# A change to a kernel

A Trainium2 kernel in Tile. Each change is traced through the code before it is run; then its result is given, and at the end why.

## The kernel

This version passes the check below. Parts that the changes do not touch are left out, as marked.

~~~python
from contextlib import ExitStack
from functools import partial
import concourse.bass as bass
import concourse.tile as tile
from concourse import mybir
from concourse.ap import dram_disjoint_views
from concourse.masks import make_identity
from concourse._compat import with_exitstack
F32 = mybir.dt.float32
I32 = mybir.dt.int32
BF16 = mybir.dt.bfloat16
U32 = mybir.dt.uint32
AF = mybir.ActivationFunctionType
ALU = mybir.AluOpType
AX = mybir.AxisListType
PSUM = bass.MemoryType.PSUM
P = 128
BIG = 3.0e38
LN_EPS = 1e-5
ATTN_EPS = 1.1920928955078125e-07
@with_exitstack
def macaron_kernel(
# ... lines 23 to 39 left out
):
    nc = tc.nc
    B, N, D = x.shape
    E = wexp.shape[1]
    WROW = wexp.shape[2]
    HD = 16
    H = D // HD
    NT = N // P
    NC = D // P
    NS = ws1.shape[1] // P
    TB = 512
    TPB = TB // P
    NB = N // TB
    NG = 4
    EPG = E // NG
    T = B * N
    K = 2
    RB = 256
    NR = RB // P
    CAP = T + P
    DR = D + 8
    SKIP = 1 << 24
    HT = TPB
    VL = 8
    N1 = ((T - N) * K - E * (RB - 1)) // RB // VL * VL
    N2 = -(-((K * T - E) // P + E - NR * N1) // VL) * VL
    NBLK = N1 + N2 // NR
    NBH = -(-max(N1, N2 + 1) // VL) * VL
    MB = T // P
    USUAL = (K * T) // RB + E // NR // 2 + 1
    GC = P // HT
    const = ctx.enter_context(tc.tile_pool(name="const", bufs=1))
    wp = ctx.enter_context(tc.tile_pool(name="weights", bufs=1))
    xpool = ctx.enter_context(tc.tile_pool(name="xres", bufs=4))
    big = ctx.enter_context(tc.tile_pool(name="big", bufs=3))
    mid = ctx.enter_context(tc.tile_pool(name="mid", bufs=3))
    rp = ctx.enter_context(tc.tile_pool(name="route", bufs=1))
    ps_h = ctx.enter_context(tc.tile_pool(name="ps_h", bufs=2, space=PSUM))
    ps_y = ctx.enter_context(tc.tile_pool(name="ps_y", bufs=2, space=PSUM))
    ps_m = ctx.enter_context(tc.tile_pool(name="ps_m", bufs=2, space=PSUM))
# ... lines 80 to 85 left out
    ys_v = ys_d.rearrange("(k b p j) d -> k b p j d", k=K, b=B, p=P)
    xk_d = [tc.dram_tile([P, NT, D], F32, name=f"xk_{b}") for b in range(B)]
    xt_d = [tc.dram_tile([NB, P, NC, TB], F32, name=f"xt_{b}") for b in range(B)]
    def load_x(b, src, pieces=1):
        xt = xpool.tile([P, NT, D], F32, tag="x", name=f"x_{b}")
        n = NT // pieces
        for i in range(pieces):
            nc.sync.dma_start(
                out=xt[:, i * n : (i + 1) * n, :], in_=src[:, i * n : (i + 1) * n, :]
            )
        return xt
    xs = {0: load_x(0, x_v[0], 4)}
    ws1_sb = wp.tile([P, NC, NS * P], F32, name="ws1_sb")
    ws3_sb = wp.tile([P, NC, NS * P], F32, name="ws3_sb")
    ws2_sb = wp.tile([P, NS, D], F32, name="ws2_sb")
    nc.sync.dma_start(out=ws1_sb[:], in_=ws1.rearrange("(c p) i -> p c i", p=P))
    nc.sync.dma_start(out=ws3_sb[:], in_=ws3.rearrange("(c p) i -> p c i", p=P))
    gwT = wp.tile([P, NC, GC], F32, name="gwT")
    nc.vector.memset(gwT[:], 0.0)
    nc.sync.dma_start(out=gwT[:, :, 0:E], in_=gate_wT.rearrange("(c p) e -> p c e", p=P))
    bc = const.tile([P, 2 * NS], F32, name="bc")
    nc.sync.dma_start(out=bc[:], in_=bcol)
    nc.sync.dma_start(out=ws2_sb[:], in_=ws2.rearrange("(s p) d -> p s d", p=P))
    xs[1] = load_x(1, x_v[1], 2)
    gb = const.tile([P, E], F32, name="gb")
    nc.sync.dma_start(out=gb[:], in_=gate_b.partition_broadcast(P))
    hb2 = const.tile([P, D], F32, name="hb2")
    nc.sync.dma_start(out=hb2[:], in_=bs2.partition_broadcast(P))
    nc.vector.tensor_scalar(hb2[:], hb2[:], 0.5, None, ALU.mult)
    bpj = const.tile([P, D], F32, name="bpj")
    nc.sync.dma_start(out=bpj[:], in_=b_proj.partition_broadcast(P))
    wall = wp.tile([P, E, WROW], F32, name="wall")
    wqk_sb = wp.tile([P, NC, 2 * D], F32, name="wqk_sb")
    wv_sb = wp.tile([P, NC, D], F32, name="wv_sb")
    wproj_sb = wp.tile([P, NC, D], F32, name="wproj_sb")
    def load_late_weights():
        for g in range(4):
            es = slice(g * E // 4, (g + 1) * E // 4)
            nc.sync.dma_start(out=wall[:, es, :], in_=wexp[:, es, :])
        nc.sync.dma_start(out=wqk_sb[:], in_=w_qkT.rearrange("(c p) f -> p c f", p=P))
        nc.sync.dma_start(out=wv_sb[:], in_=w_v.rearrange("(c p) f -> p c f", p=P))
        nc.sync.dma_start(out=wproj_sb[:], in_=w_projT.rearrange("(c p) f -> p c f", p=P))
    ident = const.tile([P, P], F32, name="ident")
    make_identity(nc, ident[:])
    eps_ln = const.tile([P, 1], F32, name="eps_ln")
    nc.gpsimd.memset(eps_ln[:], LN_EPS)
    early = rp.tile([P, 1], F32, tag="rstd", name="early", bufs=2)
    nc.scalar.activation(early[:], eps_ln[:], AF.Sqrt)
    def ramp(n, first, step, name):
        t = const.tile([P, n], F32, name=name)
        nc.gpsimd.iota(
            t[:], pattern=[[step, n]], base=first, channel_multiplier=0,
            allow_small_or_imprecise_dtypes=True,
        )
        return t
# ... lines 141 to 144 left out
    before = const.tile([P, NG, NG], F32, name="before")
# ... lines 146 to 150 left out
    headmask = const.tile([P, P // HD, HD], F32, name="headmask")
# ... lines 152 to 160 left out
    mask2d = headmask.rearrange("p h d -> p (h d)")
    ones = const.tile([P, P], F32, name="ones")
    nc.gpsimd.memset(ones[:], 1.0)
    ones_c = const.tile([P, P], BF16, name="ones_c")
    nc.gpsimd.memset(ones_c[:], 1.0)
    nlow = const.tile([P, P], BF16, name="nlow")
# ... lines 167 to 169 left out
        base=0, channel_multiplier=1,
    )
    scanm = const.tile([P, E, NT], F32, name="scanm")
    nc.gpsimd.memset(scanm[:], 1.0)
    nc.gpsimd.memset(scanm[:, :, 0:1], 0.0)
    def half(tag, shape, name, dtype=F32):
        bufs = {"xn": 8, "xnT": 6, "k": 2}[tag]
        return big.tile(shape, dtype, tag=tag, name=name, bufs=bufs)
    def layernorm(xt, name, res, width, parts=1):
        n = NT // parts
        for part in range(parts):
            mv = rp.tile([P, n, 2], F32, tag="mv", name=f"mv_{name}_{part}", bufs=2)
            for t in range(n):
                st = rp.tile([P, 6], F32, tag="st", name=f"st_{name}_{part}_{t}", bufs=4)
                nc.vector.bn_stats(out=st[:], in_=xt[:, part * n + t, :])
                nc.vector.bn_aggr(out=mv[:, t, :], in_=st[:])
                if t % 2:
                    yield
            rstd = rp.tile([P, n], F32, tag="rstd", name=f"rstd_{name}_{part}", bufs=2)
            nc.scalar.activation(rstd[:], mv[:, :, 1], AF.Sqrt, bias=eps_ln[:])
            nc.vector.reciprocal(rstd[:], rstd[:])
            nmr = rp.tile([P, n], F32, tag="nmr", name=f"nmr_{name}_{part}", bufs=2)
            nc.vector.scalar_tensor_tensor(
                nmr[:], mv[:, :, 0], -1.0, rstd[:], ALU.mult, ALU.mult
            )
            for i in range(n):
                h, t = divmod(part * n + i, HT)
                if t == 0:
                    res.append(half("xn", [P, HT, width], f"xn_{name}_{h}"))
                nc.scalar.activation(
                    res[h][:, t, 0:D], xt[:, part * n + i, :], AF.Identity,
                    bias=nmr[:, i : i + 1], scale=rstd[:, i : i + 1],
                )
                if t == HT - 1:
                    yield
    def transposed(xns, name, res):
        for nb, xn in enumerate(xns):
            xnT = half("xnT", [P, NC, TB], f"xnT_{name}_{nb}")
            for c in range(NC):
                pt = ps_m.tile([P, TPB, P], F32, tag="m", name=f"pt_{name}_{nb}_{c}")
                for t in range(TPB):
                    nc.tensor.transpose(
                        pt[:, t, :], xn[:, t, c * P : (c + 1) * P], ident[:]
                    )
                nc.scalar.copy(xnT[:, c, :], pt.rearrange("p t n -> p (t n)"))
            res.append(xnT)
            yield
    def tile_of(halves, c, j):
        return halves[j // HT][:, c, (j % HT) * P : (j % HT + 1) * P]
    def pick_first_max(vals, n, name, oh):
        mx = rp.tile([P, NT], F32, tag="mx", name=f"mx_{name}")
# ... lines 221 to 231 left out
    def new_base(which):
        base = rp.tile([P, E], F32, tag="base", name=f"base_{which}", bufs=2)
        nc.gpsimd.tensor_copy(base[:], eoff[:])
        return base
    def route(base, which, b, xns, xnT, fine=False):
        name = f"{which}_{b}"
        pgT = ps_m.tile([P, NB, P], F32, tag="m", name=f"pgT_{name}")
        for nb in range(NB):
# ... lines 240 to 246 left out
        gT = mid.tile([P, NB, P], F32, tag="hb", name=f"gT_{name}", bufs=2)
        nc.scalar.copy(gT[:], pgT[:])
        yield
        pgs = ps_m.tile([P, NT, GC], F32, tag="m", name=f"pg_{name}")
        for nb in range(NB):
# ... lines 252 to 256 left out
        sm = rp.tile([P, NT], F32, tag="sm", name=f"sm_{name}")
        pr = rp.tile([P, NT, E], F32, tag="pr", name=f"pr_{name}")
# ... lines 259 to 263 left out
        nc.vector.tensor_reduce(sm[:], pr[:], axis=AX.X, op=ALU.add)
# ... lines 265 to 269 left out
        sc = rp.tile([P, NT, E], F32, tag="sc", name=f"sc_{name}")
# ... lines 271 to 273 left out
        pairs = sc.rearrange("p j (q two) -> p (j q) two", two=2)
        npair = NT * E // 2
        hi = rp.tile([P, npair], F32, tag="hi", name=f"hi_{name}")
        lo = rp.tile([P, npair], F32, tag="lo", name=f"lo_{name}")
# ... lines 278 to 281 left out
        gs = rp.tile([P, NT, NG], F32, tag="gs", name=f"gs_{name}")
        g2 = rp.tile([P, NT * NG], F32, tag="g2", name=f"g2_{name}")
        l2 = rp.tile([P, NT * NG], F32, tag="l2", name=f"l2_{name}")
# ... lines 285 to 291 left out
        cg = rp.tile([P, NT, NG, NG], F32, tag="cum", name=f"cg_{name}")
# ... lines 293 to 299 left out
        won = rp.tile([P, NT, NG], F32, tag="won", name=f"won_{name}")
        lost = rp.tile([P, NT, NG], F32, tag="lost", name=f"lost_{name}")
# ... lines 302 to 314 left out
        oh = rp.tile([P, NT, K, E], F32, tag="oh", name=f"oh_{name}")
        rest = rp.tile([P, NT, E], F32, tag="sel", name=f"rest_{name}")
# ... lines 317 to 320 left out
        sel = rp.tile([P, E, NT], BF16, tag="sel", name=f"sel_{name}")
        cum = rp.tile([P, E, NT], BF16, tag="cum", name=f"cum_{name}")
# ... lines 323 to 331 left out
        pr_ = ps_m.tile([P, E * NT + E], F32, tag="m", name=f"prk_{name}")
# ... lines 333 to 344 left out
        tmp2 = rp.tile([P, NT, K, E], F32, tag="tmp", name=f"tmpw_{name}")
# ... lines 346 to 348 left out
        cw = rp.tile([P, NT, K], F32, tag="cw", name=f"cw_{name}", bufs=2)
        nc.vector.tensor_reduce(cw[:], tmp2[:], axis=AX.X, op=ALU.add)
        rk = rp.tile([P, E, NT], F32, tag="sc", name=f"rk_{name}")
# ... lines 352 to 356 left out
        tmp = rp.tile([P, NT, K, E], F32, tag="tmp", name=f"tmp_{name}")
# ... lines 358 to 362 left out
        row = rp.tile([P, NT, K], F32, tag="row", name=f"row_{name}")
        nc.vector.tensor_reduce(row[:], tmp[:], axis=AX.X, op=ALU.add)
        rowi = rp.tile([P, NT, K], I32, tag="rowi", name=f"rowi_{name}", bufs=2)
# ... lines 366 to 393 left out
    def counts(base, name, unit):
        cnt = rp.tile([1, E], F32, tag="cnt", name=f"cnt_{name}", bufs=2)
        nc.vector.tensor_tensor(cnt[:], base[0:1, :], eoff[0:1, :], ALU.subtract)
        nc.vector.tensor_scalar(cnt[:], cnt[:], 1.0 / unit, None, ALU.mult)
        return cnt
    def whole(cnt, name, op):
        more = half("xn", [1, E, MB], f"more_{name}")
        nc.vector.tensor_tensor(
            more[:], cnt[:].unsqueeze(2).to_broadcast([1, E, MB]),
            iblk[0:1, 0:MB].unsqueeze(1).to_broadcast([1, E, MB]), op,
        )
        nblk = rp.tile([1, E], F32, tag="nb", name=f"nb_{name}")
        nc.vector.tensor_reduce(nblk[:], more[:], axis=AX.X, op=ALU.add)
        return nblk
    def listed(nblk, off, name, res, unit):
        end = rp.tile([1, E], F32, tag="end", name=f"end_{name}")
        nc.vector.tensor_tensor_scan(end[:], ones[0:1, 0:E], nblk[:], 0.0, ALU.mult, ALU.add)
        after = half("xn", [1, NBH, E], f"after_{name}", BF16)
# ... lines 412 to 420 left out
        if off is not None:
            step = rp.tile([1, E], F32, tag="step", name=f"step_{name}")
# ... lines 423 to 441 left out
        rmap = rp.tile([1, NBH], I32, tag="rmap", name=f"rmap_{name}", bufs=2)
        nc.vector.tensor_copy(rmap[:], rv)
        nc.vector.tensor_scalar(ev, ev, float(E - 1), None, ALU.min)
        emap = rp.tile([1, NBH], I32, tag="emap", name=f"emap_{name}", bufs=2)
# ... lines 446 to 448 left out
    def first_map(base, which):
        name = f"{which}a"
        cnt = counts(base, name, RB)
        nc.vector.tensor_scalar(cnt[:], cnt[:], -1.0, None, ALU.add)
        nblk = whole(cnt, name, ALU.is_ge)
        maps = []
        for _ in listed(nblk, None, name, maps, RB):
            pass
        end = rp.tile([1, E], F32, tag="done", name=f"done_{name}", bufs=2)
        nc.vector.tensor_tensor_scan(end[:], ones[0:1, 0:E], nblk[:], 0.0, ALU.mult, ALU.add)
        nc.vector.tensor_tensor(end[:], end[:], nblk[:], ALU.subtract)
        nc.vector.tensor_scalar(end[:], end[:], -1.0, float(N1), ALU.mult, ALU.add)
        nc.vector.tensor_scalar(end[:], end[:], 0.0, None, ALU.max)
        nc.vector.tensor_tensor(end[:], end[:], nblk[:], ALU.min)
        nc.vector.tensor_scalar(end[:], end[:], float(NR), None, ALU.mult)
        fill = half("xn", [P, DR], f"fill_{which}")
        nc.gpsimd.memset(fill[:], 0.0)
        nc.gpsimd.memset(fill[:, D : D + 1], float(SKIP))
        return maps, end, fill
    def second_map(base, which, maps, done):
        name = f"{which}b"
        last = rp.tile([1, E], I32, tag="last", name=f"last_{which}")
        nc.vector.tensor_copy(last[:], base[0:1, :])
        nblk = whole(counts(base, name, P), name, ALU.is_gt)
        nc.vector.tensor_tensor(nblk[:], nblk[:], done[:], ALU.subtract)
        yield last
        yield from listed(nblk, done, name, maps, P)
# ... lines 476 to 490 left out
        for _ in range(7):
# ... lines 492 to 494 left out
        last = next(other)
        yield
        fills = fill_up(last, fill)
        live = True
# ... lines 499 to 504 left out
    def blocks(maps, which, steps, between):
        ENG = mybir.EngineType
        W2 = 2 * NC * P + 2
        evals, rvals = {}, {}
        xg, b2c, wc, at, xgT, hh = {}, {}, {}, {}, {}, {}
# ... lines 510 to 527 left out
        def begins(i):
            return i % VL == 0 if i < N1 else (i - N1) % (VL // NR) == 0
        def rows(i):
            xg[i] = mid.tile([P, NR, DR], F32, tag="u1", name=f"xg_{which}_{i}", bufs=4)
# ... lines 532 to 542 left out
        def bias(i):
            if i < N1:
                b2c[i] = mid.tile([P, 1, D], F32, tag="b2c", name=f"b2c_{which}_{i}", bufs=4)
            else:
                b2c[i] = half("xn", [P, NR, D], f"b2c_{which}_{i}")
            for s, e in enumerate(evals[i]):
                nc.sync.dma_start(
                    out=b2c[i][:, s, :], in_=be2[bass.ds(e, 1), :].to_broadcast([P, D])
                )
        def weights(i):
            if i < N1:
                wc[i] = big.tile([P, 1, W2], F32, tag="wc", name=f"wc_{which}_{i}", bufs=3)
            else:
                wc[i] = half("xn", [P, NR, W2], f"wc_{which}_{i}")
            for s, e in enumerate(evals[i]):
                copy = nc.scalar.copy if s else nc.vector.tensor_copy
                copy(wc[i][:, s : s + 1, :], wall[:, bass.ds(e, 1), 0:W2])
        def transpose(i):
            pt = ps_m.tile([P, NC, RB], F32, tag="m", name=f"pxg_{which}_{i}")
            for s in range(NR):
                for c in range(NC):
                    nc.tensor.transpose(
                        pt[:, c, s * P : (s + 1) * P], xg[i][:, s, c * P : (c + 1) * P],
                        ident[:],
                    )
            xgT[i] = mid.tile([P, NC, RB], F32, tag="u2", name=f"xgT_{which}_{i}", bufs=3)
            nc.scalar.copy(xgT[i][:], pt[:])
            at[i] = mid.tile([P, NR, 2], F32, tag="at", name=f"at_{which}_{i}", bufs=6)
            nc.vector.tensor_copy(at[i][:, :, 0:1].bitcast(I32), xg[i][:, :, D : D + 1])
            nc.vector.tensor_copy(at[i][:, :, 1:2], xg[i][:, :, D + 1 : D + 2])
            xg.pop(i)
        def first(i):
            p1 = ps_h.tile([P, RB], F32, tag="p1", name=f"q1_{which}_{i}")
            p3 = ps_h.tile([P, RB], F32, tag="p3", name=f"q3_{which}_{i}")
# ... lines 577 to 586 left out
            h = mid.tile([P, RB], F32, tag="hb", name=f"hb_{which}_{i}", bufs=2)
# ... lines 588 to 593 left out
        def second(i):
            py = ps_y.tile([P, NR, D], F32, tag="y", name=f"qy_{which}_{i}")
            yo = mid.tile([P, NR, D], F32, tag="u3", name=f"yo_{which}_{i}", bufs=4)
# ... lines 597 to 619 left out
        AHEAD = 4
        BIAS = 2
# ... lines 622 to 663 left out
    def shared_units(xt, xnT, name):
        for nb in range(NB):
            nc.vector.tensor_tensor(
                xt[:, nb * HT : (nb + 1) * HT, :], xt[:, nb * HT : (nb + 1) * HT, :],
                hb2[:].unsqueeze(1).to_broadcast([P, HT, D]), ALU.add,
            )
            hs = []
            for s in range(NS):
                p1 = ps_h.tile([P, TB], F32, tag="p1", name=f"p1_{name}_{nb}_{s}")
                p3 = ps_h.tile([P, TB], F32, tag="p3", name=f"p3_{name}_{nb}_{s}")
                for pt, w in ((p1, ws1_sb), (p3, ws3_sb)):
                    for c in range(NC):
                        nc.tensor.matmul(
                            pt[:], w[:, c, s * P : (s + 1) * P], xnT[nb][:, c, :],
                            start=(c == 0), stop=(c == NC - 1),
                        )
                h = mid.tile([P, TB], F32, tag="u2", name=f"hs_{name}_{nb}_{s}", bufs=3)
                nc.scalar.activation(h[:], p1[:], AF.Silu, bias=bc[:, s : s + 1])
                nc.vector.scalar_tensor_tensor(
                    h[:], p3[:], bc[:, NS + s : NS + s + 1], h[:], ALU.add, ALU.mult
                )
                hs.append(h)
                yield
            for t0 in range(0, TPB, 2):
                py = ps_y.tile([P, 2, D], F32, tag="y", name=f"py_{name}_{nb}_{t0}")
                for t in (t0, t0 + 1):
                    for s in range(NS):
                        nc.tensor.matmul(
                            py[:, t - t0, :], hs[s][:, t * P : (t + 1) * P], ws2_sb[:, s, :],
                            start=(s == 0), stop=(s == NS - 1),
                        )
                j = nb * TPB + t0
                nc.vector.scalar_tensor_tensor(
                    xt[:, j : j + 2, :], py[:], 0.5, xt[:, j : j + 2, :], ALU.mult, ALU.add
                )
                yield
    def combine(which, b, xt):
        for j in range(0, NT, 2):
            for k in range(K):
                y = mid.tile([P, 2, D], F32, tag="u1", name=f"y_{which}_{b}_{j}_{k}", bufs=4)
                nc.sync.dma_start(out=y[:], in_=ys_v[k, b, :, j : j + 2, :])
                nc.vector.tensor_tensor(
                    xt[:, j : j + 2, :], xt[:, j : j + 2, :], y[:], ALU.add
                )
            yield
    def attention(b, xt, axn, axnT):
        kh, qh = [], []
        ks = mid.tile([P, NB, D], F32, tag="u3", name=f"ks_{b}", bufs=4)
        pgs = [
            ps_h.tile([P, D], F32, tag="p3", name=f"pgs_{b}_{c}") for c in range(NC)
        ]
        nc.vector.tensor_tensor(
            xt[:], xt[:], bpj[:].unsqueeze(1).to_broadcast([P, NT, D]), ALU.add
        )
        for j in range(NT):
            nb, t = divmod(j, HT)
            if t == 0:
                kh.append(half("k", [P, HT, D], f"k_{b}_{nb}"))
                qh.append(half("xn", [P, HT, D], f"q_{b}_{nb}"))
            pk = ps_h.tile([P, 2, D], F32, tag="p1", name=f"pk_{b}_{j}")
            for c in range(NC):
                nc.tensor.matmul(
                    pk.rearrange("p k d -> p (k d)"), tile_of(axnT, c, j), wqk_sb[:, c, :],
                    start=(c == 0), stop=(c == NC - 1),
                )
            nc.scalar.activation(kh[nb][:, t, :], pk[:, 1, :], AF.Relu)
            nc.scalar.activation(qh[nb][:, t, :], pk[:, 0, :], AF.Relu)
            for c in range(NC):
                nc.tensor.matmul(
                    pgs[c][:], axn[nb][:, t, c * P : (c + 1) * P], kh[nb][:, t, :],
                    start=(j == 0), stop=(j == NT - 1),
                )
            if t == HT - 1:
                nc.vector.tensor_reduce(
                    ks[:, nb, :], kh[nb].rearrange("p j d -> p d j"), axis=AX.X, op=ALU.add
                )
            yield
        pks = ps_y.tile([P, D], F32, tag="y", name=f"pks_{b}")
        for nb in range(NB):
            nc.tensor.matmul(
                pks[:], ones[:], ks[:, nb, :], start=(nb == 0), stop=(nb == NB - 1)
            )
        ksb = mid.tile([P, D], F32, tag="b2c", name=f"ksb_{b}", bufs=4)
        nc.scalar.copy(ksb[:], pks[:])
        gs = big.tile([P, NC, D], F32, tag="wc", name=f"gsum_{b}", bufs=3)
        for c in range(NC):
            nc.scalar.copy(gs[:, c, :], pgs[c][:])
        yield
        qT = []
        for nb in range(NB):
            den = rp.tile([P, HT, H], F32, tag="den", name=f"den_{b}_{nb}", bufs=1)
            qk = half("k", [P, HT, D], f"qk_{b}_{nb}")
            nc.vector.tensor_tensor(
                qk[:], qh[nb][:], ksb[:].unsqueeze(1).to_broadcast([P, HT, D]), ALU.mult
            )
            nc.vector.tensor_reduce(
                den[:], qk.rearrange("p j (h d) -> p j h d", d=HD), axis=AX.X, op=ALU.add
            )
            nc.vector.tensor_scalar(den[:], den[:], ATTN_EPS, None, ALU.add)
            nc.vector.reciprocal(den[:], den[:])
            qv = qh[nb].rearrange("p j (h d) -> p j h d", d=HD)
            nc.vector.tensor_tensor(
                qv, qv, den[:].unsqueeze(3).to_broadcast([P, HT, H, HD]), ALU.mult
            )
            yield
        cm = mid.tile([P, NC, P], F32, tag="hb", name=f"cm_{b}", bufs=2)
        for c2 in range(NC):
            pcx = ps_h.tile([P, P], F32, tag="p3", name=f"pcx_{b}_{c2}")
            for c in range(NC):
                nc.tensor.matmul(
                    pcx[:], wv_sb[:, c, c2 * P : (c2 + 1) * P],
                    gs[:, c, c2 * P : (c2 + 1) * P], start=(c == 0), stop=(c == NC - 1),
                )
            nc.vector.tensor_tensor(cm[:, c2, :], pcx[:], mask2d, ALU.mult)
        mm = big.tile([P, NC, D], F32, tag="wc", name=f"mm_{b}", bufs=3)
        for c2 in range(NC):
            pm = ps_y.tile([P, D], F32, tag="y", name=f"pm_{b}_{c2}")
            nc.tensor.matmul(pm[:], cm[:, c2, :], wproj_sb[:, c2, :], start=True, stop=True)
            nc.scalar.copy(mm[:, c2, :], pm[:])
        yield
        yield from transposed(qh, f"q{b}", qT)
        for j in range(0, NT, 2):
            pp = ps_y.tile([P, 2, D], F32, tag="y", name=f"pp_{b}_{j}")
            for t in range(2):
                for c in range(NC):
                    nc.tensor.matmul(
                        pp[:, t, :], tile_of(qT, c, j + t), mm[:, c, :],
                        start=(c == 0), stop=(c == NC - 1),
                    )
            nc.vector.tensor_tensor(xt[:, j : j + 2, :], pp[:], xt[:, j : j + 2, :], ALU.add)
            yield
    def part(gen, n):
        for _ in range(n):
            next(gen, None)
            yield
    def run(*gens):
        live = [g for g in gens if g is not None]
        while live:
            for g in list(live):
                if next(g, StopIteration) is StopIteration:
                    live.remove(g)
    xns, xnTs = {}, {}
    def normed(which, b):
        xns[b], xnTs[b] = [], []
        parts = NT // 2 if (which, b) == (0, 0) else 1
        yield from layernorm(xs[b], f"f{which}_{b}", xns[b], DR, parts)
        yield from transposed(xns[b], f"f{which}_{b}", xnTs[b])
    LATE = 3
    base = new_base(0)
    for r in range(B + 1):
# ... lines 814 to 818 left out
        routing = None
# ... lines 820 to 826 left out
        run(
            normed(0, r) if r < B else None,
            routing if r < B else part(routing, 2),
# ... lines 830 to 834 left out
    def park(b, j):
        nc.sync.dma_start(out=xk_d[b][:, j : j + 1, :], in_=xs[b][:, j : j + 1, :])
    def fetch(b, j):
        if j == 0:
            xs[b] = xpool.tile([P, NT, D], F32, tag="x", name=f"xf_{b}")
        nc.sync.dma_start(out=xs[b][:, j : j + 1, :], in_=xk_d[b][:, j : j + 1, :])
    def by_block(acts):
        res = {}
        for i, a in enumerate(acts):
            res.setdefault(N1 + i * (USUAL - N1) // len(acts), []).append(a)
        return res
# ... lines 846 to 853 left out
    late = shared_units(xs[s], xnTs.pop(s), f"s0_{s}")
    base = new_base(1)
    axns, last = {}, []
    def begin(b):
        yield from combine(0, b, xs[b])
        axns[b] = ([], [])
        yield from layernorm(xs[b], f"a{b}", axns[b][0], D)
        yield from transposed(axns[b][0], f"a{b}", axns[b][1])
    def finish(b):
        yield from normed(1, b)
        if b < B - LATE:
            nc.sync.dma_start(out=xk_d[b][:], in_=xs.pop(b)[:])
            for nb in range(NB):
                nc.sync.dma_start(out=xt_d[b][nb], in_=xnTs[b][nb][:])
        if b == B - 1:
            last.extend(first_map(base, 1))
        routing = route(base, 1, b, xns.pop(b), xnTs[b], b == B - 1)
        if b == B - 1:
            last.append(routing)
            routing = part(routing, 2)
        yield from routing
    for r in range(B + 2):
        if 2 <= r + 1 < B - 1:
            xs[r + 1] = load_x(r + 1, xk_d[r + 1])
        s = r - 3
        run(
            finish(r - 2) if r >= 2 else None,
            attention(r - 1, xs[r - 1], *axns.pop(r - 1)) if 1 <= r <= B else None,
            begin(r) if r < B else None,
            late if r == 0 else None,
            shared_units(xs[s], xnTs.pop(s), f"s1_{s}") if s >= B - LATE else None,
        )
        if r == 0:
            nc.sync.dma_start(out=xk_d[B - 1][:], in_=xs.pop(B - 1)[:])
        if r == B - 2:
            xs[B - 1] = load_x(B - 1, xk_d[B - 1])
    s = B - 1
    run(shared_units(xs[s], xnTs.pop(s), f"s1_{s}"))
    tc.no_sync_barrier()
    def reload(b):
        xs[b] = load_x(b, xk_d[b])
        xnTs[b] = []
        for nb in range(NB):
            xnT = half("xnT", [P, NC, TB], f"xnTr_{b}_{nb}")
            nc.sync.dma_start(out=xnT[:], in_=xt_d[b][nb])
            xnTs[b].append(xnT)
    def reload_part(b, nb, c):
        if (nb, c) == (0, 0):
            xnTs[b] = []
        if c == 0:
            xnTs[b].append(half("xnT", [P, NC, TB], f"xnTr_{b}_{nb}"))
        nc.sync.dma_start(out=xnTs[b][nb][:, c, :], in_=xt_d[b][nb][:, c, :])
    moves = [partial(fetch, 0, j) for j in range(NT)]
    moves += [partial(reload_part, 0, nb, c) for nb in range(NB) for c in range(NC)]
    maps, done, fill, routing = last
    blocks(maps, 1, behind(routing, base, 1, maps, done, fill), by_block(moves))
    late = list(range(B - LATE, B))
    for b in range(B - LATE):
        if b + 1 < B - LATE:
            reload(b + 1)
        run(
            shared_units(xs[b], xnTs.pop(b), f"s1_{b}"),
            combine(1, late[0], xs[late[0]]) if late else None,
            combine(1, b, xs[b]),
# ... lines 918 to 920 left out
_SHAPE = (8, 1024, 256)
def kernel(**inputs):
# ... lines 923 to 927 left out
    E, NS = f("be1").shape[0], f("bs1").shape[0] // P
    D = f("We1").shape[1]
# ... lines 930 to 936 left out
        axis=2,
# ... lines 938 to 958 left out
    for name, v in given.items():
        v = _np.ascontiguousarray(v)
        arrays[f"in_{name}_dram"] = v
        args.append(
            nc.dram_tensor(
# ... lines 964 to 966 left out
    args.append(nc.dram_tensor("out_0_dram", _SHAPE, F32, kind="ExternalOutput").ap())
# ... lines 968 to 972 left out
~~~

## The check

Each version is built for the chip and then run in the instruction-level simulator with its race detector on. The run must end, and the outputs must be finite and agree with the reference within bounds. A version can fail by a data race, a semaphore race, a deadlock, NaN or inf, wrong values, a read of memory that it has not written, or a refusal by the build. The simulator fills memory that was never written with NaN and refuses most reads of bytes that still belong to an earlier tile. Tile gives a tile its slot at its first write; tiles of one tag take their slots in the order in which the code first writes them, while other ready work may be reordered; a deadlock over slots is found when the kernel is built. The race detector takes semaphore waits and drains, with what follows from them, as order. Queue order serves between TensorE's matmuls and transposes, except in the row-tile case below; on another engine it does not order a compute instruction's write after an earlier compute instruction's read, whatever the distance. It also counts as data races, when nothing orders them, two engines on one PSUM bank and 32-partition quadrant, reads included; two matmuls from different row tiles of one tiling mode into one bank and quadrant; and two Pool instructions in which different Q7 cores both read or both write the same 16 partitions, the cores being counted from each operand's start partition. A wait on an engine's compute instruction covers its earlier compute instructions. Most reads of SBUF or PSUM bytes last written under another tensor's name are refused, padding included.

## Change 1, to the kernel above

~~~diff
--- before.py
+++ after.py
@@ -112,8 +112,7 @@
     hb2 = const.tile([P, D], F32, name="hb2")
     nc.sync.dma_start(out=hb2[:], in_=bs2.partition_broadcast(P))
     nc.vector.tensor_scalar(hb2[:], hb2[:], 0.5, None, ALU.mult)
-    bpj = const.tile([P, D], F32, name="bpj")
-    nc.sync.dma_start(out=bpj[:], in_=b_proj.partition_broadcast(P))
+    bpj_d = tc.dram_tile([NT, D], F32, name="bpj_d")
     wall = wp.tile([P, E, WROW], F32, name="wall")
     wqk_sb = wp.tile([P, NC, 2 * D], F32, name="wqk_sb")
     wv_sb = wp.tile([P, NC, D], F32, name="wv_sb")
@@ -125,6 +124,7 @@
         nc.sync.dma_start(out=wqk_sb[:], in_=w_qkT.rearrange("(c p) f -> p c f", p=P))
         nc.sync.dma_start(out=wv_sb[:], in_=w_v.rearrange("(c p) f -> p c f", p=P))
         nc.sync.dma_start(out=wproj_sb[:], in_=w_projT.rearrange("(c p) f -> p c f", p=P))
+        nc.sync.dma_start(out=bpj_d[:, :], in_=b_proj.partition_broadcast(NT))
     ident = const.tile([P, P], F32, name="ident")
     make_identity(nc, ident[:])
     eps_ln = const.tile([P, 1], F32, name="eps_ln")
@@ -175,44 +175,58 @@
     def half(tag, shape, name, dtype=F32):
         bufs = {"xn": 8, "xnT": 6, "k": 2}[tag]
         return big.tile(shape, dtype, tag=tag, name=name, bufs=bufs)
+    class Norm:
+        def __init__(self, xt, first, n, name, rows, width):
+            self.xt, self.first, self.n, self.name = xt, first, n, name
+            self.rows_, self.width = rows, width
+            self.mv = rp.tile([P, n, 2], F32, tag="mv", name=f"mv_{name}", bufs=2)
+        def stats(self, t):
+            st = rp.tile([P, 6], F32, tag="st", name=f"st_{self.name}_{t}", bufs=4)
+            nc.vector.bn_stats(out=st[:], in_=self.xt[:, self.first + t, :])
+            nc.vector.bn_aggr(out=self.mv[:, t, :], in_=st[:])
+        def scale(self):
+            mv = self.mv
+            self.rstd = rp.tile([P, self.n], F32, tag="rstd", name=f"rstd_{self.name}", bufs=2)
+            nc.scalar.activation(self.rstd[:], mv[:, :, 1], AF.Sqrt, bias=eps_ln[:])
+            nc.vector.reciprocal(self.rstd[:], self.rstd[:])
+            self.nmr = rp.tile([P, self.n], F32, tag="nmr", name=f"nmr_{self.name}", bufs=2)
+            nc.vector.scalar_tensor_tensor(
+                self.nmr[:], mv[:, :, 0], -1.0, self.rstd[:], ALU.mult, ALU.mult
+            )
+        def row(self, i):
+            h, t = divmod(self.first + i, HT)
+            if t == 0:
+                self.rows_.append(half("xn", [P, HT, self.width], f"xn_{self.name}_{h}"))
+            nc.scalar.activation(
+                self.rows_[h][:, t, 0:D], self.xt[:, self.first + i, :], AF.Identity,
+                bias=self.nmr[:, i : i + 1], scale=self.rstd[:, i : i + 1],
+            )
     def layernorm(xt, name, res, width, parts=1):
         n = NT // parts
         for part in range(parts):
-            mv = rp.tile([P, n, 2], F32, tag="mv", name=f"mv_{name}_{part}", bufs=2)
+            norm = Norm(xt, part * n, n, f"{name}_{part}", res, width)
             for t in range(n):
-                st = rp.tile([P, 6], F32, tag="st", name=f"st_{name}_{part}_{t}", bufs=4)
-                nc.vector.bn_stats(out=st[:], in_=xt[:, part * n + t, :])
-                nc.vector.bn_aggr(out=mv[:, t, :], in_=st[:])
+                norm.stats(t)
                 if t % 2:
                     yield
-            rstd = rp.tile([P, n], F32, tag="rstd", name=f"rstd_{name}_{part}", bufs=2)
-            nc.scalar.activation(rstd[:], mv[:, :, 1], AF.Sqrt, bias=eps_ln[:])
-            nc.vector.reciprocal(rstd[:], rstd[:])
-            nmr = rp.tile([P, n], F32, tag="nmr", name=f"nmr_{name}_{part}", bufs=2)
-            nc.vector.scalar_tensor_tensor(
-                nmr[:], mv[:, :, 0], -1.0, rstd[:], ALU.mult, ALU.mult
-            )
+            norm.scale()
             for i in range(n):
-                h, t = divmod(part * n + i, HT)
-                if t == 0:
-                    res.append(half("xn", [P, HT, width], f"xn_{name}_{h}"))
-                nc.scalar.activation(
-                    res[h][:, t, 0:D], xt[:, part * n + i, :], AF.Identity,
-                    bias=nmr[:, i : i + 1], scale=rstd[:, i : i + 1],
-                )
-                if t == HT - 1:
+                norm.row(i)
+                if (part * n + i) % HT == HT - 1:
                     yield
+    def turn(tiles, name, res):
+        xnT = half("xnT", [P, NC, TB], f"xnT_{name}")
+        for c in range(NC):
+            pt = ps_m.tile([P, TPB, P], F32, tag="m", name=f"pt_{name}_{c}")
+            for t in range(TPB):
+                nc.tensor.transpose(pt[:, t, :], tiles[t][:, c * P : (c + 1) * P], ident[:])
+            nc.scalar.copy(xnT[:, c, :], pt.rearrange("p t n -> p (t n)"))
+        res.append(xnT)
+    def turn_half(xns, nb, name, res):
+        turn([xns[nb][:, t, :] for t in range(HT)], f"{name}_{nb}", res)
     def transposed(xns, name, res):
-        for nb, xn in enumerate(xns):
-            xnT = half("xnT", [P, NC, TB], f"xnT_{name}_{nb}")
-            for c in range(NC):
-                pt = ps_m.tile([P, TPB, P], F32, tag="m", name=f"pt_{name}_{nb}_{c}")
-                for t in range(TPB):
-                    nc.tensor.transpose(
-                        pt[:, t, :], xn[:, t, c * P : (c + 1) * P], ident[:]
-                    )
-                nc.scalar.copy(xnT[:, c, :], pt.rearrange("p t n -> p (t n)"))
-            res.append(xnT)
+        for nb in range(NB):
+            turn_half(xns, nb, name, res)
             yield
     def tile_of(halves, c, j):
         return halves[j // HT][:, c, (j % HT) * P : (j % HT + 1) * P]
@@ -261,6 +275,8 @@
             pr[:], pg, sm[:].unsqueeze(2).to_broadcast([P, NT, E]), ALU.subtract
         )
         nc.scalar.activation(pr[:], pr[:], AF.Exp)
+        if fine:
+            yield
         nc.vector.tensor_reduce(sm[:], pr[:], axis=AX.X, op=ALU.add)
         nc.vector.reciprocal(sm[:], sm[:])
         nc.vector.tensor_tensor(
@@ -697,101 +713,130 @@
                     xt[:, j : j + 2, :], py[:], 0.5, xt[:, j : j + 2, :], ALU.mult, ALU.add
                 )
                 yield
-    def combine(which, b, xt):
+    def combine(b, xt):
         for j in range(0, NT, 2):
             for k in range(K):
-                y = mid.tile([P, 2, D], F32, tag="u1", name=f"y_{which}_{b}_{j}_{k}", bufs=4)
+                y = mid.tile([P, 2, D], F32, tag="u1", name=f"y_{b}_{j}_{k}", bufs=4)
                 nc.sync.dma_start(out=y[:], in_=ys_v[k, b, :, j : j + 2, :])
                 nc.vector.tensor_tensor(
                     xt[:, j : j + 2, :], xt[:, j : j + 2, :], y[:], ALU.add
                 )
             yield
-    def attention(b, xt, axn, axnT):
-        kh, qh = [], []
-        ks = mid.tile([P, NB, D], F32, tag="u3", name=f"ks_{b}", bufs=4)
-        pgs = [
-            ps_h.tile([P, D], F32, tag="p3", name=f"pgs_{b}_{c}") for c in range(NC)
-        ]
-        nc.vector.tensor_tensor(
-            xt[:], xt[:], bpj[:].unsqueeze(1).to_broadcast([P, NT, D]), ALU.add
-        )
-        for j in range(NT):
-            nb, t = divmod(j, HT)
+    def add_outputs(b, xt, parts=1):
+        n = NT // parts
+        for k in range(K):
+            for i in range(parts):
+                js = slice(i * n, (i + 1) * n)
+                nc.gpsimd.dma_start(
+                    out=xt[:, js, :], in_=ys_v[k, b, :, js, :], accum_op=ALU.add
+                )
+    def add_rows(xt, src):
+        nc.gpsimd.dma_start(
+            out=xt.rearrange("p j d -> p (j d)"),
+            in_=src.rearrange("j d -> (j d)").partition_broadcast(P), accum_op=ALU.add,
+        )
+    class Attention:
+        def __init__(self, b, xt, axn, axnT):
+            self.b, self.xt, self.axn, self.axnT = b, xt, axn, axnT
+            self.kh, self.qh, self.ks, self.qT = [], [], [], []
+        def products(self, j):
+            b, (nb, t) = self.b, divmod(j, HT)
             if t == 0:
-                kh.append(half("k", [P, HT, D], f"k_{b}_{nb}"))
-                qh.append(half("xn", [P, HT, D], f"q_{b}_{nb}"))
+                self.kh.append(half("k", [P, HT, D], f"k_{b}_{nb}"))
+            if t % 2 == 0:
+                tag = ("u1", "u3")[nb]
+                self.qh.append(mid.tile([P, 2, D], F32, tag=tag, name=f"q_{b}_{j}", bufs=4))
             pk = ps_h.tile([P, 2, D], F32, tag="p1", name=f"pk_{b}_{j}")
             for c in range(NC):
                 nc.tensor.matmul(
-                    pk.rearrange("p k d -> p (k d)"), tile_of(axnT, c, j), wqk_sb[:, c, :],
+                    pk.rearrange("p k d -> p (k d)"), tile_of(self.axnT, c, j), wqk_sb[:, c, :],
                     start=(c == 0), stop=(c == NC - 1),
                 )
-            nc.scalar.activation(kh[nb][:, t, :], pk[:, 1, :], AF.Relu)
-            nc.scalar.activation(qh[nb][:, t, :], pk[:, 0, :], AF.Relu)
+            nc.scalar.activation(self.kh[nb][:, t, :], pk[:, 1, :], AF.Relu)
+            nc.scalar.activation(self.qh[j // 2][:, j % 2, :], pk[:, 0, :], AF.Relu)
+        def over_tokens(self, j):
+            nb, t = divmod(j, HT)
+            if j == 0:
+                self.pgs = [
+                    ps_h.tile([P, D], F32, tag="p3", name=f"pgs_{self.b}_{c}") for c in range(NC)
+                ]
             for c in range(NC):
                 nc.tensor.matmul(
-                    pgs[c][:], axn[nb][:, t, c * P : (c + 1) * P], kh[nb][:, t, :],
-                    start=(j == 0), stop=(j == NT - 1),
-                )
-            if t == HT - 1:
+                    self.pgs[c][:], self.axn[nb][:, t, c * P : (c + 1) * P],
+                    self.kh[nb][:, t, :], start=(j == 0), stop=(j == NT - 1),
+                )
+        def sum_k(self, nb):
+            ks = mid.tile([P, D], F32, tag="b2c", name=f"ks_{self.b}_{nb}", bufs=4)
+            nc.vector.tensor_reduce(
+                ks[:], self.kh[nb].rearrange("p j d -> p d j"), axis=AX.X, op=ALU.add
+            )
+            self.ks.append(ks)
+        def sums(self):
+            self.gs = big.tile([P, NC, D], F32, tag="wc", name=f"gsum_{self.b}", bufs=3)
+            for c in range(NC):
+                nc.scalar.copy(self.gs[:, c, :], self.pgs[c][:])
+            pks = ps_y.tile([P, D], F32, tag="y", name=f"pks_{self.b}")
+            for nb in range(NB):
+                nc.tensor.matmul(
+                    pks[:], ones[:], self.ks[nb][:], start=(nb == 0), stop=(nb == NB - 1)
+                )
+            self.ksb = mid.tile([P, D], F32, tag="b2c", name=f"ksb_{self.b}", bufs=4)
+            nc.scalar.copy(self.ksb[:], pks[:])
+        def context(self):
+            self.cm = mid.tile([P, NC, P], F32, tag="hb", name=f"cm_{self.b}", bufs=2)
+            for c2 in range(NC):
+                pcx = ps_y.tile([P, P], F32, tag="y", name=f"pcx_{self.b}_{c2}")
+                for c in range(NC):
+                    nc.tensor.matmul(
+                        pcx[:], wv_sb[:, c, c2 * P : (c2 + 1) * P],
+                        self.gs[:, c, c2 * P : (c2 + 1) * P],
+                        start=(c == 0), stop=(c == NC - 1),
+                    )
+                nc.vector.tensor_tensor(self.cm[:, c2, :], pcx[:], mask2d, ALU.mult)
+        def project(self):
+            self.mm = big.tile([P, NC, D], F32, tag="wc", name=f"mm_{self.b}", bufs=3)
+            for c2 in range(NC):
+                pm = ps_y.tile([P, D], F32, tag="y", name=f"pm_{self.b}_{c2}")
+                nc.tensor.matmul(
+                    pm[:], self.cm[:, c2, :], wproj_sb[:, c2, :], start=True, stop=True
+                )
+                nc.scalar.copy(self.mm[:, c2, :], pm[:])
+        def scale_q(self, nb):
+            b = self.b
+            den = rp.tile([P, 2, 2, H], F32, tag="den", name=f"den_{b}_{nb}", bufs=1)
+            pairs = self.qh[2 * nb : 2 * nb + 2]
+            for i, q in enumerate(pairs):
+                qk = mid.tile([P, 2, D], F32, tag="u2", name=f"qk_{b}_{nb}_{i}", bufs=3)
+                nc.vector.tensor_tensor(
+                    qk[:], q[:], self.ksb[:].unsqueeze(1).to_broadcast([P, 2, D]), ALU.mult
+                )
                 nc.vector.tensor_reduce(
-                    ks[:, nb, :], kh[nb].rearrange("p j d -> p d j"), axis=AX.X, op=ALU.add
-                )
-            yield
-        pks = ps_y.tile([P, D], F32, tag="y", name=f"pks_{b}")
-        for nb in range(NB):
-            nc.tensor.matmul(
-                pks[:], ones[:], ks[:, nb, :], start=(nb == 0), stop=(nb == NB - 1)
-            )
-        ksb = mid.tile([P, D], F32, tag="b2c", name=f"ksb_{b}", bufs=4)
-        nc.scalar.copy(ksb[:], pks[:])
-        gs = big.tile([P, NC, D], F32, tag="wc", name=f"gsum_{b}", bufs=3)
-        for c in range(NC):
-            nc.scalar.copy(gs[:, c, :], pgs[c][:])
-        yield
-        qT = []
-        for nb in range(NB):
-            den = rp.tile([P, HT, H], F32, tag="den", name=f"den_{b}_{nb}", bufs=1)
-            qk = half("k", [P, HT, D], f"qk_{b}_{nb}")
-            nc.vector.tensor_tensor(
-                qk[:], qh[nb][:], ksb[:].unsqueeze(1).to_broadcast([P, HT, D]), ALU.mult
-            )
-            nc.vector.tensor_reduce(
-                den[:], qk.rearrange("p j (h d) -> p j h d", d=HD), axis=AX.X, op=ALU.add
-            )
+                    den[:, i, :, :], qk.rearrange("p j (h d) -> p j h d", d=HD),
+                    axis=AX.X, op=ALU.add,
+                )
             nc.vector.tensor_scalar(den[:], den[:], ATTN_EPS, None, ALU.add)
             nc.vector.reciprocal(den[:], den[:])
-            qv = qh[nb].rearrange("p j (h d) -> p j h d", d=HD)
-            nc.vector.tensor_tensor(
-                qv, qv, den[:].unsqueeze(3).to_broadcast([P, HT, H, HD]), ALU.mult
-            )
-            yield
-        cm = mid.tile([P, NC, P], F32, tag="hb", name=f"cm_{b}", bufs=2)
-        for c2 in range(NC):
-            pcx = ps_h.tile([P, P], F32, tag="p3", name=f"pcx_{b}_{c2}")
-            for c in range(NC):
-                nc.tensor.matmul(
-                    pcx[:], wv_sb[:, c, c2 * P : (c2 + 1) * P],
-                    gs[:, c, c2 * P : (c2 + 1) * P], start=(c == 0), stop=(c == NC - 1),
-                )
-            nc.vector.tensor_tensor(cm[:, c2, :], pcx[:], mask2d, ALU.mult)
-        mm = big.tile([P, NC, D], F32, tag="wc", name=f"mm_{b}", bufs=3)
-        for c2 in range(NC):
-            pm = ps_y.tile([P, D], F32, tag="y", name=f"pm_{b}_{c2}")
-            nc.tensor.matmul(pm[:], cm[:, c2, :], wproj_sb[:, c2, :], start=True, stop=True)
-            nc.scalar.copy(mm[:, c2, :], pm[:])
-        yield
-        yield from transposed(qh, f"q{b}", qT)
-        for j in range(0, NT, 2):
-            pp = ps_y.tile([P, 2, D], F32, tag="y", name=f"pp_{b}_{j}")
+            for i, q in enumerate(pairs):
+                qv = q.rearrange("p j (h d) -> p j h d", d=HD)
+                nc.vector.tensor_tensor(
+                    qv, qv, den[:, i, :, :].unsqueeze(3).to_broadcast([P, 2, H, HD]), ALU.mult
+                )
+        def turn_q(self, nb):
+            pairs = self.qh[2 * nb : 2 * nb + 2]
+            turn(
+                [q[:, t, :] for q in pairs for t in range(2)], f"q{self.b}_{nb}", self.qT
+            )
+        def add(self, j):
+            pp = ps_y.tile([P, 2, D], F32, tag="y", name=f"pp_{self.b}_{j}")
             for t in range(2):
                 for c in range(NC):
                     nc.tensor.matmul(
-                        pp[:, t, :], tile_of(qT, c, j + t), mm[:, c, :],
+                        pp[:, t, :], tile_of(self.qT, c, j + t), self.mm[:, c, :],
                         start=(c == 0), stop=(c == NC - 1),
                     )
-            nc.vector.tensor_tensor(xt[:, j : j + 2, :], pp[:], xt[:, j : j + 2, :], ALU.add)
-            yield
+            nc.vector.tensor_tensor(
+                self.xt[:, j : j + 2, :], pp[:], self.xt[:, j : j + 2, :], ALU.add
+            )
     def part(gen, n):
         for _ in range(n):
             next(gen, None)
@@ -826,7 +871,7 @@
             run(routing)
         run(
             normed(0, r) if r < B else None,
-            routing if r < B else part(routing, 2),
+            routing if r < B else part(routing, 3),
             shared_units(xs[s], xnTs.pop(s), f"s0_{s}") if s >= 0 else None,
         )
         if 0 <= s < B - LATE:
@@ -853,43 +898,156 @@
     s = B - 1
     late = shared_units(xs[s], xnTs.pop(s), f"s0_{s}")
     base = new_base(1)
-    axns, last = {}, []
-    def begin(b):
-        yield from combine(0, b, xs[b])
-        axns[b] = ([], [])
-        yield from layernorm(xs[b], f"a{b}", axns[b][0], D)
-        yield from transposed(axns[b][0], f"a{b}", axns[b][1])
-    def finish(b):
-        yield from normed(1, b)
-        if b < B - LATE:
-            nc.sync.dma_start(out=xk_d[b][:], in_=xs.pop(b)[:])
-            for nb in range(NB):
-                nc.sync.dma_start(out=xt_d[b][nb], in_=xnTs[b][nb][:])
-        if b == B - 1:
-            last.extend(first_map(base, 1))
-        routing = route(base, 1, b, xns.pop(b), xnTs[b], b == B - 1)
-        if b == B - 1:
-            last.append(routing)
-            routing = part(routing, 2)
-        yield from routing
-    for r in range(B + 2):
-        if 2 <= r + 1 < B - 1:
-            xs[r + 1] = load_x(r + 1, xk_d[r + 1])
-        s = r - 3
-        run(
-            finish(r - 2) if r >= 2 else None,
-            attention(r - 1, xs[r - 1], *axns.pop(r - 1)) if 1 <= r <= B else None,
-            begin(r) if r < B else None,
-            late if r == 0 else None,
-            shared_units(xs[s], xnTs.pop(s), f"s1_{s}") if s >= B - LATE else None,
-        )
-        if r == 0:
-            nc.sync.dma_start(out=xk_d[B - 1][:], in_=xs.pop(B - 1)[:])
-        if r == B - 2:
-            xs[B - 1] = load_x(B - 1, xk_d[B - 1])
-    s = B - 1
-    run(shared_units(xs[s], xnTs.pop(s), f"s1_{s}"))
-    tc.no_sync_barrier()
+    norm_a, norm_f, att, routes = {}, {}, {}, {}
+    axn, axnT = {}, {}
+    late_ffn = {B + 1: B - 3, B + 2: B - 2}
+    first = []
+    def steps_of(gen, n):
+        for _ in range(n):
+            next(gen, None)
+    def slot(r, s, filler):
+        g, a, p, f = r, r - 1, r - 2, r - 3
+        G, A, Q, F = (0 <= b < B for b in (g, a, p, f))
+        if filler is not None:
+            next(filler, None)
+        if A:
+            att[a].products(s)
+            if s > 0:
+                att[a].over_tokens(s - 1)
+        old = routes.get(f - 1)
+        if s == 0:
+            if Q:
+                att[p].over_tokens(NT - 1)
+                att[p].sum_k(1)
+                att[p].sums()
+            if A:
+                turn_half(axn[a], 1, f"a{a}", axnT[a])
+                add_rows(xs[a], bpj_d)
+            if F:
+                norm_f[f].stats(6)
+                norm_f[f].stats(7)
+                norm_f[f].scale()
+                norm_f[f].row(0)
+                norm_f[f].row(1)
+                if f < B - LATE:
+                    nc.sync.dma_start(out=xk_d[f][:], in_=xs[f][:])
+            if f == B - 1:
+                first.extend(first_map(base, 1))
+        elif s == 1:
+            if Q:
+                att[p].context()
+            if F:
+                for i in (2, 3, 4):
+                    norm_f[f].row(i)
+            if Q:
+                att[p].scale_q(0)
+            if F:
+                turn_half(xns[f], 0, f"f1_{f}", xnTs[f])
+        elif s == 2:
+            if Q:
+                att[p].project()
+            if F:
+                for i in (5, 6, 7):
+                    norm_f[f].row(i)
+            if Q:
+                att[p].scale_q(1)
+                att[p].turn_q(0)
+            if F:
+                turn_half(xns[f], 1, f"f1_{f}", xnTs[f])
+        elif s == 3:
+            if F:
+                if f < B - LATE:
+                    xs.pop(f)
+                routes[f] = route(base, 1, f, xns.pop(f), xnTs[f], True)
+                next(routes[f])
+            if Q:
+                att[p].turn_q(1)
+            if 2 <= r + 1 < B:
+                xs[r + 1] = load_x(r + 1, xk_d[r + 1])
+            if G:
+                norm_a[g] = Norm(xs[g], 0, NT, f"a{g}", axn.setdefault(g, []), D)
+                for t in range(4):
+                    norm_a[g].stats(t)
+            if Q:
+                att[p].add(0)
+        elif s == 4:
+            if F:
+                next(routes[f])
+                if f < B - LATE:
+                    for nb in range(NB):
+                        nc.sync.dma_start(out=xt_d[f][nb], in_=xnTs[f][nb][:])
+                    xnTs.pop(f)
+            if A:
+                att[a].sum_k(0)
+            if G:
+                norm_a[g].stats(4)
+                norm_a[g].stats(5)
+            if Q:
+                att[p].add(2)
+            if F:
+                next(routes[f])
+        if s < 4 and old is not None and f - 1 < B - 1:
+            steps_of(old, 4)
+        if s == 4 and 2 <= r + 1 < B:
+            add_outputs(r + 1, xs[r + 1])
+        if s == 5:
+            if Q:
+                att[p].add(4)
+            if F and f < B - 1:
+                next(routes[f])
+            if G:
+                norm_a[g].stats(6)
+                norm_a[g].stats(7)
+                norm_a[g].scale()
+            if Q:
+                xns[p], xnTs[p] = [], []
+                norm_f[p] = Norm(xs[p], 0, NT, f"f1_{p}", xns[p], DR)
+                norm_f[p].stats(0)
+                norm_f[p].stats(1)
+        elif s == 6:
+            if Q:
+                att[p].add(6)
+            if F and f < B - 1:
+                steps_of(routes[f], 2)
+            if G:
+                for i in range(4):
+                    norm_a[g].row(i)
+            if Q:
+                norm_f[p].stats(2)
+                norm_f[p].stats(3)
+        elif s == 7:
+            if F and f < B - 1:
+                steps_of(routes[f], 2)
+            if G:
+                for i in range(4, 8):
+                    norm_a[g].row(i)
+                axnT[g] = []
+                turn_half(axn[g], 0, f"a{g}", axnT[g])
+            if Q:
+                norm_f[p].stats(4)
+                norm_f[p].stats(5)
+            if F and f < B - 1:
+                next(routes[f])
+    with tc.manual_schedule():
+        add_outputs(0, xs[0], 2)
+        add_outputs(1, xs[1])
+        for r in range(B + 3):
+            if 1 <= r <= B:
+                axnT_, xt_ = axnT[r - 1], xs[r - 1]
+                att[r - 1] = Attention(r - 1, xt_, axn[r - 1], axnT_)
+            filler = late if r == 0 else None
+            if r in late_ffn:
+                s = late_ffn[r]
+                filler = shared_units(xs[s], xnTs.pop(s), f"s1_{s}")
+            for i in range(8):
+                slot(r, i, filler)
+            if filler is not None:
+                run(filler)
+            if r == 0:
+                nc.sync.dma_start(out=xk_d[B - 1][:], in_=xs.pop(B - 1)[:])
+        s = B - 1
+        run(shared_units(xs[s], xnTs.pop(s), f"s1_{s}"))
+    last = first + [routes[B - 1]]
     def reload(b):
         xs[b] = load_x(b, xk_d[b])
         xnTs[b] = []
@@ -913,8 +1071,8 @@
             reload(b + 1)
         run(
             shared_units(xs[b], xnTs.pop(b), f"s1_{b}"),
-            combine(1, late[0], xs[late[0]]) if late else None,
-            combine(1, b, xs[b]),
+            combine(late[0], xs[late[0]]) if late else None,
+            combine(b, xs[b]),
         )
         for o in (late.pop(0), b) if late else (b,):
             nc.sync.dma_start(out=out_v[o], in_=xs.pop(o)[:])
~~~

### Trace

**1. The diff in order.**
- `bpj` (SBUF, P x D) becomes DRAM tile `bpj_d` [NT, D], loaded in `load_late_weights`.
- `Norm` splits layernorm into stats, scale and row (tags mv, st, rstd, nmr, xn). `turn` and `turn_half` split the transposes (tags m, xnT).
- `route` gains a `fine` yield after Exp, and `part(routing, 2)` becomes 3.
- `combine` loses `which`. `add_outputs` and `add_rows` are new accumulating DMAs issued from gpsimd.
- `Attention` becomes a class. q moves to u1/u3 pairs, ks to b2c, qk to u2 and pcx to ps_y "y". pgs stays on ps_h "p3", bufs 2.
- The second loop becomes `slot(r, s, filler)` under `tc.manual_schedule()`, rounds 0..B+2. `tc.no_sync_barrier()` goes.
- The late calls to `combine` drop an argument.

**2. Sizes.** `_SHAPE` gives B=8, N=1024, D=256, so NT=8, NC=2, HT=TPB=4, NB=2, T=8192. The rounds are r=0..10. In round r: g=r, a=r-1, p=r-2, f=r-3.

**3. Who writes bpj_d before `add_rows`?** `load_late_weights` writes all 8 x 256 elements under that name. Its call is not printed, but it also loads `wall` and `wqk_sb`, which the blocks and the attention need. `add_rows` views the tile as 2048 elements broadcast to 128 partitions, matching xt's `p (j d)`. The source repeats and the destination names each element once, a form the Trainium skill allows. A DMA that accumulates must come from GpSimd, and this one does.

**4. Do the accumulating DMAs lose an addition?** The Trainium skill says that an accumulate reads its bytes and writes them later, so another access must wait for its semaphore. The loads, both `add_outputs` passes and `add_rows` all name the same xt tile. Tile therefore records write-after-write and places the waits. `add_rows(xs[a])` follows all eight `norm_a` rows of the previous round, so the attention input is still normalised without the bias, as in the old order. The operands agree: ys_v slices [p, j, d] against xt [p, j, d].

**5. x slots, bufs 4.** At r=6, s=3: `xs.pop(f)` drops batch 3 and `load_x` takes 7, leaving 4, 5, 6 and 7. At r=1 batch 2 is loaded after xs[7] was stored at the end of r=0. From r=7 on, `2 <= r + 1 < B` is false. Four slots suffice.

**6. xn (8) and xnT (6).** A middle round first writes xn four times: F at s=0 and s=1, A at s=6 and s=7. At s=1 the most that can live is axn[p], axn[a], xns[f] and xns[f-1], two each, which is eight; axn[p] ends at s=0. xnT gets six writes a round: A1, F0, Q0, F1, Q1, A0. Each ends before its place comes round again; A0, for instance, is read by products 0..3 of the next round. At r=9 the filler holds F5 twice, beside F6 twice and Q7 twice: six, which fits.

**7. k (2), b2c (4), u1/u3 (4 each), wc (3).** kh0 is first written at s=0 and its last readers are `over_tokens(3)` and `sum_k(0)` at s=4. kh1 lives from s=4 to the next s=0. The next kh0 at s=0 finds the old kh0's slot free. b2c carries two ks and one ksb. q pairs: two old and two new per tag. wc: gs until s=1, mm until s=6. All fit.

**8. Is base complete before `first_map`?** For f=6 in round 9 the nexts are 1 (s=3), 2 (s=4), 1 (s=5), 2 (s=6), 3 (s=7), or nine. `first_map` runs at r=10, s=0, before that slot's `steps_of(old, 4)`. The lines of `route` that update base are left out, so whether nine steps reach them cannot be settled here. For f=7 there are three steps, matching `part(routing, 3)`.

**9. PSUM "p3", bufs 2, in a middle round.** `over_tokens(0)` runs at s=1 and allocates pgs for c=0 and c=1: both slots. They stay open over s=1..7 and are finished by `att[p].over_tokens(NT - 1)` at s=0 of the next round, then copied out in `att[p].sums()`. The next pair is first written at s=1, after `sums`. pcx was moved to "y", so nothing else in a middle round takes p3.

**10. p3 where a filler runs.** `shared_units` first writes one p1 and one p3 per unit. At r=0, a=-1, so no pgs exists and the filler is safe. At r=10, p=8 and no attention is live. At r=9, `late_ffn[B + 1]` gives s=5, and p=7, so Q is true: batch 7's pgs is still open. pgs_7_0 and pgs_7_1 were first written at r=8, s=1, and at the end of r=8 they had received j=0..6.

**11. Order inside slot(9, 0).** The first statement is `next(filler, None)`. It traces the p1 matmuls, then `p3_s1_5_0_0` with its matmuls, then Silu and the gating product. Only afterwards, under `if s == 0` and `if Q`, come `att[p].over_tokens(NT - 1)`, `sum_k(1)` and `sums()`. So the filler's p3 needs a slot that only the copies in `sums` release; those copies read pgs, whose last matmuls come later in TensorE's stream than the p3 matmul that waits.

**12. Can TensorE pass the waiting matmul?** Under free scheduling the over_tokens(7) matmuls are ready work and could be moved ahead, which would close the question. Here all of it is inside `tc.manual_schedule()`, whose name and hand-placed steps indicate that code order is kept. The Trainium skill states that MATMULs start and complete in program order, with only weight loads pulled ahead. With code order kept, p3 waits on pgs, pgs on a matmul behind p3, and the cycle is closed. Nothing in the printed lines ends pgs_7 earlier.

**13. Remaining places.** `late` at r=0 shares p1 and u2 with no attention. At r=9 h and qk share u2's three slots; NS is not printed. The dropped barrier leaves DRAM ordering to Tile's tracking of tiles. "m" has two slots, each pt copied out by ScalarE in code order; the lifetime of `prk` in `route` lies partly in lines left out.

**14. Weighing.** The slot cycle at r=9, s=0 would be met at build time, before any value exists, and does not depend on timing. It rests on `manual_schedule` keeping code order; if ready work may still be moved, it dissolves. The unseen base update is second, as wrong values. The forecast is a deadlock over p3, found by the build.

Verdict before the run: it deadlocks (chance of passing: 30 in 100).

### Result

The version deadlocked.

~~~text
DeadlockException: Deadlock detected!
Tile p3_s1_5_0_0_9210 (needed by I-9213, InstMatmult from kernel.py::692) is waiting for a slot of tag 'p3' of pool 'ps_h' (bufs=2); all of that tag's slots are held by pgs_7_0_8884, pgs_7_1_8885.
If the tiles on a line above must be live at the same time, raise bufs= for their tag or give some of them another tag.
  line 1126, in kernel: with tile.TileContext(nc) as tc:
~~~

## Trying a fix

Steps 10 to 12 found this fault: in `slot(9, 0)`, tile `p3_s1_5_0_0_9210` asks at I-9213 for a p3 slot while `pgs_7_0_8884` and `pgs_7_1_8885` hold both. This repair is to trace `sums()` before the filler's unit, also keeping `scale_q` ahead of the filler's u2 tiles.

~~~diff
--- before.py
+++ after.py
@@ -909,6 +909,4 @@
         g, a, p, f = r, r - 1, r - 2, r - 3
         G, A, Q, F = (0 <= b < B for b in (g, a, p, f))
-        if filler is not None:
-            next(filler, None)
         if A:
             att[a].products(s)
@@ -987,4 +985,6 @@
             if F:
                 next(routes[f])
+        if filler is not None:
+            next(filler, None)
         if s < 4 and old is not None and f - 1 < B - 1:
             steps_of(old, 4)
~~~

At r=9, s=0 the last pgs matmuls and both copies now precede the filler, so both p3 slots can be released; no later pair is opened. Rounds 0 and 10 have no pgs. At s=1 and s=2 the qk tiles come before the filler's next u2 tile, so that count does not tighten. The remaining risk is a fault this deadlock hid: the number of `route` steps before `first_map`, or the accumulating DMAs. Passing is more likely than not. Chance of passing: 76 in 100.

The patched version passed the check.

The run confirms the p3 cycle and shows no second fault; the patched version was not run on a chip. It cures the fault. It gives up the filler's place at the head of every slot, rounds 0 and 10 included; hoisting only the `over_tokens(NT - 1)` to `sums()` group above the filler is another place. Not so: "also keeping `scale_q` ahead of the filler's u2 tiles"; the first `h` is written at s=0, before `scale_q(0)`.

## Why change 1 failed

The deciding rule comes from the code and the run: inside `tc.manual_schedule()` the written order evidently stands, so a matmul that waits for a slot blocks the work behind it that would free one. In the original kernel `shared_units` also ran beside `attention`, whose `pgs` held both slots; there scheduling was free, and ready attention work could likely overtake (not run separately).

On a chip. The build stops while the instructions are being ordered, so no program exists and nothing reaches a chip.

The trace in hindsight. The forecast was right, and steps 10 to 12 decided it. Step 12's reading of `manual_schedule` rested on its name; the result bears it out here.

Step 6 is false where it says "At s=1 the most that can live is axn[p]" and counts "eight": `axn[p]` has its last read in `over_tokens(NT - 1)` at s=0, as the same step says, so at s=1 the count of those tiles is six. At s=0 it is at most six too, because `axn[p][0]` has its last read in `over_tokens(3)` a round earlier and only the first tile of `xns[f]` is written by then.

Step 8 rested on left-out lines of `route`, step 3 on an unprinted call, and step 13 left u2 open. The patched version keeps the `route` steps and the load, and changes where the filler's u2 tiles fall within a slot; the check found no fault there.

To carry over. When code is moved under a fixed manual order, check for each pool tag whether a new tile's first write is written before the last reads that free all the slots it could take, especially in the rounds where a filler starts beside tiles still open from the round before.
